# A change to a kernel

A Trainium2 kernel in raw Bass. Each change is traced through the code before it is run; then its result is given, and at the end why.

## The inputs

From the reference program:

~~~python
kernel_name = 'mk_adj_preln_d2_adj_r2_5f3689'
~~~

The reference program's inputs, by name, type and shape:

~~~text
x: float32 [4096, 128]
adj: float32 [4096, 4096]
L0_gnn_weight: float32 [128, 128]
L0_gnn_bias: float32 [128]
L1_gnn_context: float32 [4096, 256]
L1_gnn_W_common: float32 [128, 256]
L1_gnn_w_left: float32 [128]
L1_gnn_b_left: float32 []
L1_gnn_w_right: float32 [128]
L1_gnn_b_right: float32 []
~~~

## The kernel

This version passes the check below. Parts that the changes do not touch are left out, as marked.

~~~python
# ... lines 1 to 3 stand in the diff
F32 = mybir.dt.float32
F16 = mybir.dt.float16
BF16 = mybir.dt.bfloat16
I8 = mybir.dt.int8
ALU = mybir.AluOpType
ACT = mybir.ActivationFunctionType
AX_X = mybir.AxisListType.X
RMAX = bass.bass_isa.ReduceOp.max
P = 128
Q = 32
NQ = P // Q
L = 4
CH = L * P
XSLOTS = 4
# ... lines 18 to 23 stand in the diff
ARTANH_CLIP = 1.0 - 1e-7
LN_EPS = 1e-5
SLOPE = 0.2
SCALE = 4096.0
class Steps:
    def __init__(self, eng, sem, base=0):
        self.eng, self.sem, self.base, self.n = eng, sem, base, 0
    def __call__(self, ins):
        self.n += 1
        ins.then_inc(self.sem, 1)
        self.eng.wait_ge(self.sem, self.base + self.n)
def bass_two_graph_layers(nc, x, adj, weight, bias, context, w_common, w_left, b_left, w_right, b_right, out):
    N, D = x.shape
    C = context.shape[1]
    NK = N // P
    NC = N // CH
    TH = NC * HALVES
    GW = 2 * D + 2
    assert D == P and NC % 2 == 0 and NC >= 4 and w_common.shape == (P, C)
    with ExitStack() as ctx:
        def sb(name, shape, dt):
            return ctx.enter_context(nc.sbuf_tensor(name, shape, dt))
        def sem(name):
            return ctx.enter_context(nc.semaphore(name))
        mask = sb("mask", [P, NC, NK, CH], I8)
        h2_room = sb("h2_room", [P, NK * D * 4], I8)
        phase_1_bytes = NK * D * 4 + XSLOTS * CH * L * 4 + TSLOTS * CH * 4
        phase_2_bytes = 2 * NK * GW * 2 + 3 * 2 * L * CH * 2
        room = sb("room", [P, max(phase_1_bytes, phase_2_bytes) + CH * 4], I8)
        relu_u = sb("relu_u", [P, L, D], F32)
# ... lines 54 to 67 stand in the diff
            for s in shape:
                n *= s
            v = tensor[:, offset:offset + n * size].bitcast(dt)
            if len(shape) == 2:
                v = v.rearrange("p (a b) -> p a b", a=shape[0])
            if len(shape) == 3:
                v = v.rearrange("p (a b c) -> p a b c", a=shape[0], b=shape[1])
            return v
        o = 0
        xt = view(room, o, [NK, D], F32)
        o += NK * D * 4
        loaded = view(room, o, [XSLOTS, L * NQ, L * Q], F32)
        o += XSLOTS * CH * L * 4
        turned = view(room, o, [TSLOTS, CH], F32)
# ... lines 82 to 100 left out
        neg_part = view(h2_room, o, [2, GW], F32)
        o += 2 * GW * 4
        y = view(h2_room, o, [L, D], F32)
        o += L * D * 4
        x1k = view(h2_room, o, [L, D], F32)
        nl = [nl_even, nl_odd]
        scratch = mask[:, :, :, :].rearrange("p c k i -> p (c k i)")
        place = [NK * CH]
        for n, slots in enumerate((pos, neg, pos, neg)):
            slots.append(view(scratch, n * L * CH * 2, [L, CH], BF16))
        def tmp(shape):
            n = 4
            for d in shape:
                n *= d
# ... lines 115 to 138 stand in the diff
        zeroed, ident_made, powers_made = sem("ident_zeroed"), sem("ident_made"), sem("powers_made")
        adj_in = [sem(f"adj_loaded_{s}") for s in range(XSLOTS)]
        block_turned, block_multiplied, half_signed = sem("block_turned"), sem("block_multiplied"), sem("half_signed")
        dve_step, pool_step, weight_heads, weights_summed = (sem("dve_step"), sem("pool_step"), sem("weight_heads"),
# ... lines 143 to 149 stand in the diff
        mx_done, mx_squared, mx_copied = sem("mx_done"), sem("mx_squared"), sem("mx_copied")
        roots_asked, roots_done = sem("roots_asked"), sem("roots_done")
# ... lines 152 to 162 stand in the diff
        shrunk_ready, tanh_ready = sem("shrunk_ready"), sem("tanh_ready")
        xk_loaded, x1_ready, x1_stored = sem("xk_loaded"), sem("x1_ready"), sem("x1_stored")
        var_ready, std_ready, norm2_ready, h2_ready = (sem("var_ready"), sem("std_ready"), sem("norm2_ready"),
# ... lines 166 to 179 left out
        x_l, cx_l = (t.rearrange("(s b l q) d -> l b q s d", b=NQ, l=L, q=Q) for t in (x, context))
# ... lines 181 to 201 left out
        def by_l(t, l, j=None):
            v = t.rearrange("p (s l) d -> p l s d", l=L)[:, l]
            return v if j is None else v[:, j * L:(j + 1) * L]
# ... lines 205 to 207 left out
        groups = [(u // 2, u % 2, [L * s + u // 2 for s in range(L * (u % 2), L * (u % 2) + L)])
                  for u in range(NK // L)]
        NG = len(groups)
        assert NK // L // 2 == L
# ... lines 212 to 221 stand in the diff
                for b in range(NQ):
                    sp.dma_start(os[b], xk[b * Q:(b + 1) * Q]).then_inc(x1_stored, 16)
            def load_x(p):
                if not (isinstance(p, int) and p == 0):
                    sp.wait_ge(x1_stored, p * (16 * NQ))
                    sp.wait_ge(h2_ready, p)
                xs = pick(x_n, p)
                for b in range(NQ):
                    sp.dma_start(xk[b * Q:(b + 1) * Q], xs[b]).then_inc(xk_loaded, 16)
            def load(c, _):
                rows = pick(adj_n, c)
                for g in range(NC):
                    if not (isinstance(c, int) and c == 0 and g < XSLOTS):
                        sp.wait_ge(block_turned, c * NK + L * (g - XSLOTS + 1))
# ... lines 236 to 241 stand in the diff
                        load_x(c - 1)
            chunked(sp, load)
            store_x1(NC - 2)
            load_x(NC - 1)
            def neg_left_row(c, parity):
                sp.dma_start(nl[parity], (nl_dram[c * L:(c + 1) * L] if isinstance(c, int) else
                                          nl_dram[bass.ds(c * L, L)]).rearrange("(a l) p -> a (l p)", a=1)
                             .broadcast_to([P, CH])).then_inc(nl_loaded[parity], 16)
            def rows_out(p):
                os = pick(out_n, p)
                for b in range(NQ):
                    sp.dma_start(x1k[b * Q:(b + 1) * Q], os[b]).then_inc(x1_loaded, 16)
# ... lines 254 to 266 left out
            sp.wait_ge(x1_stored, NC * 16 * NQ)
# ... lines 268 to 273 left out
            rows_out(NC - 2)
            rows_out(NC - 1)
# ... lines 276 to 281 stand in the diff
            pool.wait_ge(zeroed, 1)
            nc.gpsimd.affine_select(out=ident[:], in_=ident[:], compare_op=ALU.not_equal, fill=1.0, base=0,
                                    pattern=[[-1, P]], channel_multiplier=1).then_inc(ident_made, 1)
            pool.dma_start(Wc, w_common).then_inc(context_weights_in, 16)
            for n, w in enumerate((w_left, w_right)):
                pool.dma_start(wlr[:, n:n + 1], w.rearrange("(d a) -> d a", a=1)).then_inc(context_weights_in, 16)
            for n, w in enumerate((b_left, b_right)):
                pool.dma_start(wlr[:, 2 + n:3 + n], w.broadcast_to([P, 1])).then_inc(context_weights_in, 16)
            pool.wait_ge(powers_made, 1)
            inv_root, root = (powers[:, n:n + 1] for n in (0, L))
            def power(dst, src, exponent):
                n = src.shape[1]
                return nc.gpsimd.tensor_tensor(dst, src, exponent.broadcast_to([P, n]), ALU.pow)
            pool.wait_ge(bias_summed, 1)
            power(post[:, 1:2], post[:, 0:1], root)
            power(post[:, 3:4], post[:, 0:1], inv_root).then_inc(bias_powers, 1)
# ... lines 298 to 324 stand in the diff
            pool.wait_ge(weight_cols, 1)
            for g in range(NC):
                ks, place_of = (slice(n * L, n * L + L) for n in (g, (g - 1) % NC))
                scaled, head, rest = h2[:, place_of, :], G[0][:, ks, 0:D], G[0][:, ks, D:2 * D]
# ... lines 329 to 339 left out
            def last_steps(c, parity):
# ... lines 341 to 348 left out
                pool.wait_ge(x1_loaded, c * (16 * NQ) + 16 * NQ)
                nc.gpsimd.tensor_tensor(y, y, x1k, ALU.add).then_inc(y_ready, 1)
            chunked(pool, last_steps)
        @block.tensor
        def _(pe):
            pe.wait_ge(ident_made, 1)
            pe.wait_ge(weights_in, 16 * 3)
            pe.transpose(ps_W[:, 0:P], W_in, ident[:]).then_inc(small_turned, 1)
# ... lines 357 to 367 stand in the diff
                    pe.wait_ge(h_ready, L * (u + 1))
                    if u >= 2:
                        pe.wait_ge(hT_copied, u - 1)
                    for n, k in enumerate(groups[u][2]):
                        mm = pe.transpose(ps_hT[u % 2][:, n * P:(n + 1) * P], h[:, k, :], ident[:])
                    mm.then_inc(hT_turned, 1)
                if u >= 1:
                    t = u - 1
                    pe.wait_ge(hT_copied, t + 1)
                    if t >= 2:
# ... lines 378 to 405 stand in the diff
                    pe.wait_ge(relu_ready, p)
                    pe.wait_ge(u_squared, p)
                for l in range(L):
                    mm = pe.transpose(support[:, l, :], support_T[:, l * P:(l + 1) * P], ident[:])
                mm.then_inc(support_turned, 1)
            def product(c, parity):
                number = isinstance(c, int)
                if not number or c >= 2:
                    pe.wait_ge(support_copied, c - 1)
                for k in range(NK):
                    pe.wait_ge(block_turned, c * NK + k + 1)
                    if number and c == 0:
                        pe.wait_ge(xt_ready, k + 1)
                    pe.matmul(acc[parity], xt[:, k, :], turned[:, k % TSLOTS, :],
# ... lines 420 to 428 stand in the diff
                number = isinstance(c, int)
                for g in range(NC):
                    pe.wait_ge(parts_ready, c * NC + g + 1)
                    for t in range(L):
# ... lines 433 to 439 left out
                        for kk in range(L):
# ... lines 441 to 444 left out
                            for w, part in ((0, neg), (1, pos)):
                                mm = pe.matmul(ps[:, 2 * t + w, 0:GW], part[slot(c, g)][:, kk, t * P:(t + 1) * P],
                                               G[w][:, k, :], start=(k == 0), stop=(k == NK - 1))
                        if g == NC - 1:
                            mm.then_inc(rows_summed, 1)
                        elif t == L - 1:
                            mm.then_inc(parts_used, 1)
            chunked(pe, attend)
        @block.scalar
        def _(act):
# ... lines 455 to 464 stand in the diff
                    act.wait_ge(mx_done, u - 1)
                nc.scalar.activation(hT[:, u % 2, :], ps_hT[u % 2], ACT.Copy).then_inc(hT_copied, 1)
# ... lines 467 to 475 stand in the diff
                    nc.scalar.activation(h[:, k, :], x_in[:, k, :], ACT.Relu, bias=sv[:, 3, k:k + 1],
                                         scale=sv[:, 2, k:k + 1]).then_inc(h_ready, 1)
                if u >= 1:
                    copy_hT(u - 1)
                if u >= 2:
                    copy_mx(u - 2)
# ... lines 482 to 508 stand in the diff
                    act.wait_ge(block_multiplied, p * NK + NK)
                    if not (isinstance(p, int) and p == 0):
                        act.wait_ge(support_turned, p)
                    nc.scalar.activation(support_T[:], acc_of[0], ACT.Copy).then_inc(support_copied, 1)
                def squares():
                    act.wait_ge(relu_ready, p + 1)
                    nc.scalar.activation(sq1, support, ACT.Square).then_inc(u_squared, 1)
                    nc.scalar.activation(sq2, relu_u[:], ACT.Square).then_inc(relu_squared, 1)
                def tanh():
                    act.wait_ge(shrunk_ready, p + 1)
                    nc.scalar.activation(post[:, 28:32], post[:, 24:28], ACT.Tanh).then_inc(tanh_ready, 1)
                def normed():
                    act.wait_ge(norm2_ready, p + 1)
                    if isinstance(p, int) and p == NC - 1:
                        act.wait_ge(rest0_ready, 1)
                    for l in range(L):
                        dst = (h2[:, row + l, :] if isinstance(p, int) else
                               h2[:, bass.ds(row + l, 1), :].rearrange("p o d -> p (o d)"))
                        ins = nc.scalar.activation(dst, xk[:, l, :], ACT.Relu, bias=post[:, 36 + l:37 + l],
                                                   scale=post[:, 48 + l:49 + l])
                    ins.then_inc(h2_ready, 1)
                return {0: copy, 4: squares, 8: tanh, 13: normed}
            acc_of = [None]
            def signs(c, parity):
                number = isinstance(c, int)
# ... lines 534 to 549 stand in the diff
            acc_of[0] = acc[1]
            last = post_steps(NC - 1)
            last[0]()
            last[4]()
            def edges(c, parity):
                number = isinstance(c, int)
                mc = mask[:, c] if number else mask[:, bass.ds(c, 1)].rearrange("p o k i -> p (o k) i")
                for g in range(NC):
                    if number and c == 0:
                        act.wait_ge(h2_ready, g + 1)
                        for k in range(g * L, g * L + L):
                            nc.scalar.activation(G[1][:, k, 0:D], h2[:, k, :], ACT.Copy,
                                                 scale=s1_col[:, k:k + 1]).then_inc(head_ready, 1)
# ... lines 563 to 572 left out
                    nc.scalar.activation(neg[slot(c, g)], mc[:, g * L:(g + 1) * L, :], ACT.Relu,
                                         scale=4.0).then_inc(edges_ready, 1)
# ... lines 575 to 590 left out
            def scale_rows(p):
                for t in range(L):
# ... lines 593 to 595 left out
                    nc.scalar.activation(neg_part[:, t % 2, :], ps[:, 2 * t, 0:GW], ACT.Copy,
                                         scale=cols(b_col, p * L + t, 1)).then_inc(neg_scaled, 1)
# ... lines 598 to 601 left out
        def _(dve):
            v = nc.vector
            step = Steps(dve, dve_step)
            def affine0(l):
                dve.wait_ge(rstd0_ready, l + 1)
                v.scalar_tensor_tensor(out=cols_l(sv[:, 3, :], l), in0=by_l(mv0, l)[:, :, 0], scalar=-1.0,
                                       in1=cols_l(sv[:, 2, :], l), op0=ALU.mult, op1=ALU.mult).then_inc(
                    affine_ready, 1)
            for l in range(L):
                dve.wait_ge(x_in_sem[l], 16 * NQ)
                ks = range(l, NK, L)
# ... lines 613 to 617 left out
                for k in ks:
                    ins = v.bn_aggr(mv0[:, k, :], stats0[:, k, :])
# ... lines 620 to 641 stand in the diff
                    dve.wait_ge(h_squared, u + 1)
                    v.reduce_sum(cols_l(sv[:, 5, :], l, j), by_l(x_in, l, j), AX_X)
                if u >= 2:
                    l, j, ks = groups[u - 2]
# ... lines 646 to 654 stand in the diff
                step(v.tensor_scalar(p, n, cap, None, ALU.min))
                v.tensor_scalar(lo, p, 1.0, None, ALU.add)
                v.tensor_scalar(hi, p, -1.0, 1.0, ALU.mult, ALU.add).then_inc(act_asked, 1)
# ... lines 658 to 663 left out
                dve.wait_ge(act_done, asked)
                step(v.tensor_tensor(lo, lo, hi, ALU.subtract))
                step(v.scalar_tensor_tensor(out=s, in0=lo, scalar=-0.5, in1=s, op0=ALU.mult, op1=ALU.add))
                step(v.tensor_tensor(s, s, m, ALU.mult))
# ... lines 668 to 674 stand in the diff
            step(v.tensor_scalar(P1, sv[:, 11, :], MAX_NORM, None, ALU.min))
            step(v.tensor_tensor(X2, P1, P1, ALU.mult))
            step(v.tensor_tensor(P1, P1, sv[:, 25, :], ALU.mult))
            XY = sv[:, 16, :]
# ... lines 679 to 691 left out
            step(v.tensor_tensor(T2, A, B, ALU.mult))
            step(v.tensor_tensor(T2, T2, MB, ALU.mult))
            step(v.scalar_tensor_tensor(out=T1, in0=T2, scalar=2.0, in1=T1, op0=ALU.mult, op1=ALU.add))
# ... lines 695 to 739 stand in the diff
                chain = Steps(dve, dve_step, p * POST + step.n)
                UI, RN, INV, F, VN, TH_, TF, CO = (post[:, a:b] for a, b in (
                    (8, 12), (12, 16), (16, 20), (20, 24), (24, 28), (28, 32), (32, 36), (56, 60)))
                def relu():
                    dve.wait_ge(support_turned, p + 1)
                    v.tensor_scalar(relu_u[:], support, 0.0, None, ALU.max).then_inc(relu_ready, 1)
                def sums():
                    dve.wait_ge(u_squared, p + 1)
                    v.reduce_sum(post[:, 0:4], sq1, AX_X)
                    dve.wait_ge(relu_squared, p + 1)
                    chain(v.reduce_sum(post[:, 4:8], sq2, AX_X))
                    v.tensor_scalar(post[:, 0:8], post[:, 0:8], MIN_NORM2, None, ALU.max).then_inc(sums_ready, 1)
                def shrink():
                    dve.wait_ge(norms_ready, p + 1)
                    chain(v.tensor_scalar(F, UI, ARTANH_RIM, 1.0, ALU.mult, ALU.min))
                    v.tensor_tensor(VN, F, RN, ALU.mult).then_inc(shrunk_ready, 1)
                def residual():
                    dve.wait_ge(tanh_ready, p + 1)
                    v.reciprocal(INV, VN)
                    chain(v.scalar_tensor_tensor(out=TF, in0=TH_, scalar=MAX_NORM, in1=F, op0=ALU.min, op1=ALU.mult))
                    chain(v.tensor_tensor(CO, TF, INV, ALU.mult))
                    dve.wait_ge(xk_loaded, p * (16 * NQ) + 16 * NQ)
                    for l in range(L):
                        ins = v.scalar_tensor_tensor(out=xk[:, l, :], in0=relu_u[:, l, :], scalar=CO[:, l:l + 1],
                                                     in1=xk[:, l, :], op0=ALU.mult, op1=ALU.add)
                    ins.then_inc(x1_ready, 1)
                def spread():
                    dve.wait_ge(x1_ready, p + 1)
                    for l in range(L):
                        ins = v.bn_stats(stats[:, l, :], xk[:, l, :])
                    chain(ins)
                    v.memset(post[:, 61:62], 0.0)
                    for l in range(L):
                        ins = v.bn_aggr(mv[:, l, :], stats[:, l, :])
                    chain(ins)
                    v.tensor_scalar(post[:, 40:44], mv[:, :, 1], LN_EPS, None, ALU.add).then_inc(var_ready, 1)
                def affine():
                    dve.wait_ge(std_ready, p + 1)
                    if not first:
                        dve.wait_ge(h2_ready, p)
                    v.scalar_tensor_tensor(out=post[:, 36:40], in0=mv[:, :, 0], scalar=-1.0, in1=post[:, 48:52],
                                           op0=ALU.mult, op1=ALU.mult).then_inc(norm2_ready, 1)
                    chain_len[0] = chain.n
                return {6: relu, 10: sums, 14: shrink, 18: residual, 21: spread, 25: affine}
# ... lines 784 to 802 stand in the diff
            last = [f for _, f in sorted(post_steps(NC - 1).items())]
# ... lines 804 to 809 stand in the diff
            dve.wait_ge(weight_heads, 1)
            for w, s_col in ((0, s0_col), (1, s1_col)):
                ins = v.tensor_tensor(G[w][:, :, 2 * D + 1], s_col[:], G[w][:, :, 2 * D], ALU.subtract)
# ... lines 813 to 820 left out
            def split(c, parity):
                number = isinstance(c, int)
# ... lines 823 to 865 left out
def kernel(**inputs):
# ... lines 867 to 871 left out
    arrays, args = {}, []
    for name in _INS:
# ... lines 874 to 877 left out
        args.append(nc.dram_tensor(f"in_{name}_dram", a.shape, _mybir.dt.from_np(a.dtype), kind="ExternalInput").ap())
    for i, (shape, dtype) in enumerate(_OUTS):
        dt = _mybir.dt.from_np(_np.dtype(dtype))
        args.append(nc.dram_tensor(f"out_{i}_dram", shape, dt, kind="ExternalOutput").ap())
# ... lines 882 to 884 left out
~~~

## The check

Each version is built for the chip and then run in the instruction-level simulator with its race detector on. The run must end, and the outputs must be finite and agree with the reference within bounds. A version can fail by a data race, a semaphore race, a deadlock, NaN or inf, wrong values, a read of memory that it has not written, or a refusal by the build. The simulator fills memory that was never written with NaN and refuses most reads of bytes that still belong to an earlier tile. The race detector takes semaphore waits and drains, with what follows from them, as order. Queue order serves between TensorE's matmuls and transposes, except in the row-tile case below; on another engine it does not order a compute instruction's write after an earlier compute instruction's read, whatever the distance. It also counts as data races, when nothing orders them, two engines on one PSUM bank and 32-partition quadrant, reads included; two matmuls from different row tiles of one tiling mode into one bank and quadrant; and two Pool instructions in which different Q7 cores both read or both write the same 16 partitions, the cores being counted from each operand's start partition. A wait on an engine's compute instruction covers its earlier compute instructions. Most reads of SBUF or PSUM bytes last written under another tensor's name are refused, padding included.

## Change 1, to the kernel above

~~~diff
--- before.py
+++ after.py
@@ -1,3 +1,4 @@
+import math
 from contextlib import ExitStack
 import concourse.bass as bass
 from concourse import mybir
@@ -18,6 +19,8 @@
 HB = 2
 HALVES = L // HB
 TSLOTS = 4
+XT_AHEAD = 4
+BESIDE = 8
 MIN_NORM2 = 1e-30
 MAX_NORM = 1.0 - 1e-5
 ARTANH_RIM = 6.103033822758835
@@ -54,14 +57,14 @@
         xk = sb("xk", [P, L, D], F32)
         ident = sb("ident", [P, P], F32)
         r_col = sb("r_col", [P, NK], F32)
-        a_col = sb("a_col", [P, NK], F32)
-        b_col = sb("b_col", [P, NK], F32)
-        s1_col = sb("s1_col", [P, NK], F32)
-        s0_col = sb("s0_col", [P, NK], F32)
+        factors = sb("factors", [P, 4, NK], F32)
+        a_col, b_col, s1_col, s0_col = (factors[:, n, :] for n in range(4))
         post = sb("post", [P, 64], F32)
         stats = sb("stats", [P, L, 6], F32)
         mv = sb("mv", [P, L, 2], F32)
         powers = sb("powers", [P, 2 * L], F32)
+        euler = sb("euler", [P, 1], F32)
+        constants = sb("constants", [P, 3], F32)
         def view(tensor, offset, shape, dt):
             size = {F32: 4, F16: 2, BF16: 2}[dt]
             n = 1
@@ -115,24 +118,21 @@
             place[0] += n
             assert place[0] <= NC * NK * CH
             return view(scratch, place[0] - n, shape, F32)
-        x_in, h, mx, cx = tmp([NK, D]), tmp([NK, D]), tmp([NK, D]), tmp([NK, C])
-        W_in, WT, WTb, b_colv, hb_colv = tmp([D]), tmp([D]), tmp([1]), tmp([1]), tmp([1])
+        cx, v_rows, w_wide, lr, extreme = tmp([NK, C]), tmp([2, C]), tmp([2, P]), tmp([2, NK]), tmp([NK])
+        neg_l, wlr, Wc = tmp([NK]), tmp([4]), tmp([C])
+        x_in, h, mx = tmp([NK, D]), tmp([NK, D]), tmp([NK, D + 1])
+        W_in, WT, b_colv, hb_colv = tmp([D]), tmp([D + 1]), tmp([1]), tmp([1])
         bias_b, hb, b_sq = tmp([D]), tmp([D]), tmp([D])
-        Wc, wlr, vc = tmp([C]), tmp([4]), tmp([2, 2])
-        hT, cxT, fb = tmp([2, L * P]), tmp([2, L * P]), tmp([2, D])
+        hT, fb = tmp([2, L * P]), tmp([XT_AHEAD, D])
         stats0, mv0 = tmp([NK, 6]), tmp([NK, 2])
-        sv = tmp([26, NK])
-        nlT, l_col = tmp([P]), tmp([NK])
+        sv, table_cells = tmp([26, NK]), tmp([5])
+        products = x_in.rearrange("p k d -> p (k d)")[:, 0:BESIDE * C].rearrange("p (k c) -> p k c", c=C)
         ps = ctx.enter_context(nc.psum_tensor("ps", [P, 8, 512], F32))
         acc = [ps[:, 0, :], ps[:, 1, :]]
         support, sq1, sq2 = (ps[:, n, :].rearrange("p (l d) -> p l d", l=L) for n in (5, 6, 7))
         ps_hT = [ps[:, 0, :], ps[:, 1, :]]
-        ps_mx = [ps[:, n, :].rearrange("p (l d) -> p l d", l=L) for n in (2, 3)]
-        ps_mb = ps[:, 4, 0:NK]
-        ps_W, ps_v = ps[:, 5, 0:P + 1], ps[:, 5, P + 4:P + 8]
-        ps_lr = ps[:, 5, 256:256 + 2 * NK]
-        ps_cxT = [ps[:, 6, :], ps[:, 7, :]]
-        ps_nl = ps[:, 4, 128:128 + P]
+        ps_mx = [ps[:, n:n + 2, 0:2 * (D + 1)].rearrange("p n (a d) -> p n a d", a=2) for n in (2, 6)]
+        ps_v, ps_W = ps[:, 4, :], ps[:, 5, 0:P + 1]
         nl_dram = nc.dram_tensor("neg_left", (NK, P), F32, kind="Internal").ap()
         weights_in, context_weights_in = sem("weights_in"), sem("context_weights_in")
         x_in_sem, cx_in = [sem(f"x_loaded_{l}") for l in range(L)], [sem(f"context_loaded_{l}") for l in range(L)]
@@ -143,7 +143,7 @@
                                                             sem("weights_summed"))
         bias_summed, bias_powers, bias_tanh, bias_ready = (sem("bias_summed"), sem("bias_powers"), sem("bias_tanh"),
                                                            sem("bias_ready"))
-        small_turned, wt_copied, wtb_made = sem("small_turned"), sem("wt_copied"), sem("wtb_made")
+        small_turned, wt_copied, w_widened = sem("small_turned"), sem("wt_copied"), sem("w_widened")
         var0_ready, rstd0_ready, affine_ready, h_ready = (sem("var0_ready"), sem("rstd0_ready"), sem("affine_ready"),
                                                           sem("h_ready"))
         hT_turned, hT_copied, h_squared = sem("hT_turned"), sem("hT_copied"), sem("h_squared")
@@ -152,11 +152,8 @@
         act_asked, act_done = sem("act_asked"), sem("act_done")
         tangent_scales, fb_ready, xt_ready = sem("tangent_scales"), sem("fb_ready"), sem("xt_ready")
         v_made, v_copied = sem("v_made"), sem("v_copied")
-        cx_turned, cx_copied, lr_made = sem("context_turned"), sem("context_copied"), sem("lr_made")
-        rmax_part, rmax_all = sem("rmax_part"), sem("rmax_all")
-        nl_ready, nl_turned, nl_copied, nl_stored = (sem("nl_ready"), sem("nl_turned"), sem("nl_copied"),
-                                                     sem("nl_stored"))
-        expo_asked, expo_done = sem("expo_asked"), sem("expo_done")
+        beside_step, rmax_all, nl_stored, factors_ready = (sem("beside_step"), sem("rmax_all"), sem("nl_stored"),
+                                                           sem("factors_ready"))
         support_copied, support_turned = sem("support_copied"), sem("support_turned")
         relu_ready, u_squared, relu_squared = sem("relu_ready"), sem("u_squared"), sem("relu_squared")
         sums_ready, norms_ready = sem("sums_ready"), sem("norms_ready")
@@ -212,10 +209,11 @@
         block = ctx.enter_context(nc.Block())
         @block.sync
         def _(sp):
-            for t, src, into in ((x_in, x_l, x_in_sem), (cx, cx_l, cx_in)):
+            def load_nodes(t, src, into):
                 for l in range(L):
                     for b in range(NQ):
                         sp.dma_start(by_l(t, l)[b * Q:(b + 1) * Q], src[l, b]).then_inc(into[l], 16)
+            load_nodes(x_in, x_l, x_in_sem)
             def store_x1(p):
                 sp.wait_ge(x1_ready, p + 1)
                 os = pick(out_n, p)
@@ -236,6 +234,8 @@
                     for b in range(NQ):
                         sp.dma_start(loaded[b * Q:(b + 1) * Q, g % XSLOTS], rows[g, b]).then_inc(
                             adj_in[g % XSLOTS], 16)
+                    if isinstance(c, int) and c == 0 and g == XSLOTS - 1:
+                        load_nodes(cx, cx_l, cx_in)
                     if g == 1 and not (isinstance(c, int) and c < 2):
                         store_x1(c - 2)
                     if g == 3 and not (isinstance(c, int) and c < 1):
@@ -276,6 +276,9 @@
             sp.wait_ge(out_stored, NC * 16 * NQ)
         @block.gpsimd
         def _(pool):
+            nc.gpsimd.memset(euler[:], math.e)
+            for n, value in enumerate((SLOPE, SCALE, 0.0)):
+                nc.gpsimd.memset(constants[:, n:n + 1], value)
             nc.gpsimd.memset(powers[:, 0:L], -0.5)
             nc.gpsimd.memset(powers[:, L:2 * L], 0.5).then_inc(powers_made, 1)
             nc.gpsimd.memset(ident[:], 0.0).then_inc(zeroed, 1)
@@ -298,27 +301,83 @@
             for l in range(L):
                 pool.wait_ge(var0_ready, l + 1)
                 power(cols_l(sv[:, 2, :], l), cols_l(sv[:, 0, :], l), inv_root).then_inc(rstd0_ready, 1)
-            for u, (l, j, ks) in enumerate(groups):
-                pool.wait_ge(h_ready, L * (u + 1))
-                nc.gpsimd.tensor_tensor(by_l(x_in, l, j), by_l(h, l, j), by_l(h, l, j), ALU.mult).then_inc(h_squared, 1)
-            for n, rows in enumerate((2, 1)):
-                pool.wait_ge(roots_asked, n + 1)
-                ss = sv[:, 5:5 + rows, :].rearrange("p a k -> p (a k)")
-                inv = sv[:, 24:24 + rows, :].rearrange("p a k -> p (a k)")
-                power(inv, ss, inv_root).then_inc(roots_done, 1)
-                pool.wait_ge(roots_done, 2 * n + 1)
-                power(ss, ss, root).then_inc(roots_done, 1)
-            pool.wait_ge(rmax_part, 1)
-            nc.gpsimd.partition_all_reduce(post[:, 63:64], post[:, 62:63], P, RMAX).then_inc(rmax_all, 1)
-            pool.wait_ge(nl_copied, 1)
-            pool.dma_start(nl_dram, nlT[0:NK, :]).then_inc(nl_stored, 16)
+            pool.wait_ge(context_weights_in, 16 * 5)
+            nc.gpsimd.tensor_copy(w_wide, wlr[:, 0:2].unsqueeze(2).broadcast_to([P, 2, P])).then_inc(w_widened, 1)
+            for u in range(NG + 2):
+                if u < NG:
+                    l, j, ks = groups[u]
+                    pool.wait_ge(h_ready, L * (u + 1))
+                    nc.gpsimd.tensor_tensor(by_l(x_in, l, j), by_l(h, l, j), by_l(h, l, j), ALU.mult).then_inc(
+                        h_squared, 1)
+                if u >= 2:
+                    l, j, ks = groups[u - 2]
+                    pool.wait_ge(mx_copied, u - 1)
+                    pool.wait_ge(h_squared, u - 1)
+                    got = by_l(mx, l, j)[:, :, 0:D]
+                    nc.gpsimd.tensor_tensor(by_l(h, l, j), got, got, ALU.mult).then_inc(mx_squared, 1)
+            side = Steps(pool, beside_step)
+            def left_or_right(w, part):
+                ks = slice(part * BESIDE, (part + 1) * BESIDE)
+                if w == 0 and part == 0:
+                    pool.wait_ge(v_copied, 1)
+                    pool.wait_ge(roots_asked, 1)
+                    for l in range(L):
+                        pool.wait_ge(cx_in[l], 16 * NQ)
+                side(nc.gpsimd.tensor_tensor(products, cx[:, ks, :],
+                                             v_rows[:, w, :].unsqueeze(1).broadcast_to([P, BESIDE, C]), ALU.mult))
+                n = C // 2
+                while n:
+                    dst = products[:, :, 0:n] if n > 1 else lr[:, w, ks].unsqueeze(2)
+                    side(nc.gpsimd.tensor_tensor(dst, products[:, :, 0:n], products[:, :, n:2 * n], ALU.add))
+                    n //= 2
+            def exponents():
+                tt = nc.gpsimd.tensor_tensor
+                side(tt(r_col[:], lr[:, 1, :], wlr[:, 3:4].broadcast_to([P, NK]), ALU.add))
+                side(tt(lr[:, 0, :], lr[:, 0, :], wlr[:, 2:3].broadcast_to([P, NK]), ALU.add))
+                side(tt(neg_l, constants[:, 2:3].broadcast_to([P, NK]), lr[:, 0, :], ALU.subtract))
+                pool.dma_start(nl_dram.rearrange("k p -> p k"), neg_l, allow_slow_non_contiguous=True).then_inc(
+                    nl_stored, 16)
+                n, src = NK // 2, r_col[:]
+                while n:
+                    side(tt(extreme[:, 0:n], src[:, 0:n], src[:, n:2 * n], ALU.max))
+                    n, src = n // 2, extreme
+                nc.gpsimd.partition_all_reduce(extreme[:, 1:2], extreme[:, 0:1], P, RMAX).then_inc(rmax_all, 1)
+                pool.wait_ge(rmax_all, 1)
+                R = extreme[:, 1:2].broadcast_to([P, NK])
+                side(tt(a_col, lr[:, 0, :], R, ALU.add))
+                side(tt(s1_col, r_col[:], R, ALU.subtract))
+                side(tt(b_col, a_col, constants[:, 0:1].broadcast_to([P, NK]), ALU.mult))
+                side(tt(s0_col, s1_col, constants[:, 0:1].broadcast_to([P, NK]), ALU.mult))
+                side(tt(lr[:, 0, :], a_col, b_col, ALU.max))
+                side(tt(a_col, a_col, lr[:, 0, :], ALU.subtract))
+                side(tt(b_col, b_col, lr[:, 0, :], ALU.subtract))
+            def exponentials(n):
+                two = factors[:, 2 * n:2 * n + 2, :].rearrange("p a k -> p (a k)")
+                side(nc.gpsimd.tensor_tensor(two, euler[:].broadcast_to([P, 2 * NK]), two, ALU.pow))
+                if n == 1:
+                    nc.gpsimd.tensor_tensor(two, two, constants[:, 1:2].broadcast_to([P, 2 * NK]), ALU.mult).then_inc(
+                        factors_ready, 1)
+                    pool.wait_ge(nl_stored, 16)
+            parts = [(left_or_right, (w, part)) for w in range(2) for part in range(NK // BESIDE)]
+            parts += [(exponents, ()), (exponentials, (0,)), (exponentials, (1,))]
+            def beside(n=1):
+                for _ in range(n):
+                    if parts:
+                        f, args = parts.pop(0)
+                        f(*args)
+            beside(4)
             def norms(p):
                 pool.wait_ge(sums_ready, p + 1)
                 nc.gpsimd.tensor_tensor(post[:, 8:16], post[:, 0:8], powers[:], ALU.pow).then_inc(norms_ready, 1)
             def inverse_std(p):
                 pool.wait_ge(var_ready, p + 1)
                 nc.gpsimd.tensor_tensor(post[:, 48:52], post[:, 40:44], powers[:, 0:L], ALU.pow).then_inc(std_ready, 1)
-            with pool.Fori(0, NC - 1) as p:
+            for p in range(4):
+                norms(p)
+                beside()
+                inverse_std(p)
+                beside()
+            with pool.Fori(4, NC - 1) as p:
                 norms(p)
                 inverse_std(p)
             norms(NC - 1)
@@ -357,11 +416,9 @@
             pe.wait_ge(bias_ready, 1)
             pe.matmul(ps_W[:, P:P + 1], W_in, hb_colv, start=True, stop=True).then_inc(small_turned, 1)
             pe.wait_ge(wt_copied, 1)
-            pe.wait_ge(wtb_made, 1)
-            pe.wait_ge(context_weights_in, 16 * 5)
-            for hf in range(2):
-                mm = pe.matmul(ps_v[:, 2 * hf:2 * hf + 2], Wc[:, hf * P:(hf + 1) * P], wlr[:, 0:2], start=True,
-                               stop=True)
+            pe.wait_ge(w_widened, 1)
+            for w in range(2):
+                mm = pe.matmul(ps_v[:, w * C:(w + 1) * C], w_wide[:, w, :], Wc, start=True, stop=True)
             mm.then_inc(v_made, 1)
             for u in range(NG + 1):
                 if u < NG:
@@ -378,28 +435,8 @@
                         pe.wait_ge(mx_copied, t - 1)
                     for n, k in enumerate(groups[t][2]):
                         lhs = hT[:, t % 2, n * P:(n + 1) * P]
-                        pe.matmul(ps_mx[t % 2][:, n, :], lhs, WT, start=True, stop=True)
-                        mm = pe.matmul(ps_mb[:, k:k + 1], lhs, WTb, start=True, stop=True)
+                        mm = pe.matmul(ps_mx[t % 2][:, n // 2, n % 2, :], lhs, WT, start=True, stop=True)
                     mm.then_inc(mx_done, 1)
-            pe.wait_ge(v_copied, 1)
-            for l in range(L):
-                pe.wait_ge(cx_in[l], 16 * NQ)
-            for u in range(NK // 2 + 1):
-                if u < NK // 2:
-                    if u >= 2:
-                        pe.wait_ge(cx_copied, u - 1)
-                    for n in range(4):
-                        mm = pe.transpose(ps_cxT[u % 2][:, n * P:(n + 1) * P],
-                                          cx[:, 2 * u + n // 2, (n % 2) * P:(n % 2 + 1) * P], ident[:])
-                    mm.then_inc(cx_turned, 1)
-                if u >= 1:
-                    t = u - 1
-                    pe.wait_ge(cx_copied, t + 1)
-                    for n in range(4):
-                        k = 2 * t + n // 2
-                        mm = pe.matmul(ps_lr[:, 2 * k:2 * k + 2], cxT[:, t % 2, n * P:(n + 1) * P],
-                                       vc[:, n % 2, :], start=(n % 2 == 0), stop=(n % 2 == 1))
-            mm.then_inc(lr_made, 1)
             def turn_support(p):
                 pe.wait_ge(support_copied, p + 1)
                 if not (isinstance(p, int) and p == 0):
@@ -420,9 +457,6 @@
                               start=(k == 0), stop=(k == NK - 1)).then_inc(block_multiplied, 1)
                     if k == 4 and not (number and c == 0):
                         turn_support(c - 1)
-                    if k == 8 and number and c == 0:
-                        pe.wait_ge(nl_ready, 1)
-                        pe.transpose(ps_nl[0:NK, :], sv[:, 23, :], ident[:]).then_inc(nl_turned, 1)
             chunked(pe, product)
             turn_support(NC - 1)
             def attend(c, parity):
@@ -455,10 +489,10 @@
             act.dma_start(W_in, weight).then_inc(weights_in, 16)
             act.dma_start(b_colv, bias.rearrange("(d a) -> d a", a=1)).then_inc(weights_in, 16)
             act.dma_start(bias_b, bias.rearrange("(a d) -> a d", a=1).broadcast_to([P, D])).then_inc(weights_in, 16)
-            act.wait_ge(small_turned, 1)
-            nc.scalar.activation(WT, ps_W[:, 0:P], ACT.Copy).then_inc(wt_copied, 1)
             act.wait_ge(bias_powers, 1)
             nc.scalar.activation(post[:, 2:3], post[:, 1:2], ACT.Tanh).then_inc(bias_tanh, 1)
+            act.wait_ge(small_turned, 2)
+            nc.scalar.activation(WT, ps_W, ACT.Copy).then_inc(wt_copied, 1)
             def copy_hT(u):
                 act.wait_ge(hT_turned, u + 1)
                 if u >= 2:
@@ -467,9 +501,8 @@
             def copy_mx(u):
                 l, j, ks = groups[u]
                 act.wait_ge(mx_done, u + 1)
-                act.wait_ge(h_squared, u + 1)
-                nc.scalar.activation(by_l(h, l, j), ps_mx[u % 2], ACT.Square).then_inc(mx_squared, 1)
-                nc.scalar.activation(by_l(mx, l, j), ps_mx[u % 2], ACT.Copy).then_inc(mx_copied, 1)
+                nc.scalar.activation(by_l(mx, l, j).rearrange("p (n a) d -> p n a d", a=2), ps_mx[u % 2],
+                                     ACT.Copy).then_inc(mx_copied, 1)
             for u, (l, j, ks) in enumerate(groups):
                 act.wait_ge(affine_ready, l + 1)
                 for k in ks:
@@ -482,27 +515,24 @@
             copy_hT(NG - 1)
             copy_mx(NG - 2)
             copy_mx(NG - 1)
-            def copy_cx(u):
-                act.wait_ge(cx_turned, u + 1)
-                nc.scalar.activation(cxT[:, u % 2, :], ps_cxT[u % 2], ACT.Copy).then_inc(cx_copied, 1)
             act.wait_ge(v_made, 1)
-            nc.scalar.activation(vc.rearrange("p a b -> p (a b)"), ps_v, ACT.Copy).then_inc(v_copied, 1)
-            todo = list(range(NK // 2))
-            def some_cx(n):
-                for _ in range(n):
-                    copy_cx(todo.pop(0))
-            some_cx(4)
-            for n, (fn, row, rows) in enumerate(((ACT.Ln, 8, 2), (ACT.Tanh, 11, 1), (ACT.Ln, 8, 2))):
-                act.wait_ge(act_asked, n + 1)
-                nc.scalar.activation(sv[:, row:row + rows, :], sv[:, row:row + rows, :], fn).then_inc(act_done, 1)
-                if n < 2:
-                    some_cx(2 if n == 0 else 8)
-            some_cx(len(todo))
+            nc.scalar.activation(v_rows.rearrange("p a b -> p (a b)"), ps_v, ACT.Copy).then_inc(v_copied, 1)
+            act.wait_ge(powers_made, 1)
+            for n, (asked, count, fn, row, rows, done) in enumerate((
+                    (roots_asked, 1, ACT.Sqrt, 5, 2, roots_done), (act_asked, 1, ACT.Ln, 8, 2, act_done),
+                    (act_asked, 2, ACT.Tanh, 11, 1, act_done), (roots_asked, 2, ACT.Sqrt, 5, 1, roots_done),
+                    (act_asked, 3, ACT.Ln, 8, 2, act_done))):
+                nc.scalar.activation(table_cells[:, n:n + 1], powers[:, L:L + 1], fn)
+                act.wait_ge(asked, count)
+                nc.scalar.activation(sv[:, row:row + rows, :], sv[:, row:row + rows, :], fn).then_inc(done, 1)
+            def bias_part(k):
+                if k >= XT_AHEAD:
+                    act.wait_ge(xt_ready, k - XT_AHEAD + 1)
+                nc.scalar.activation(fb[:, k % XT_AHEAD, :], hb, ACT.Copy, scale=sv[:, 14, k:k + 1]).then_inc(
+                    fb_ready, 1)
             act.wait_ge(tangent_scales, 1)
-            for k in range(NK):
-                if k >= 2:
-                    act.wait_ge(xt_ready, k - 1)
-                nc.scalar.activation(fb[:, k % 2, :], hb, ACT.Copy, scale=sv[:, 14, k:k + 1]).then_inc(fb_ready, 1)
+            for k in range(XT_AHEAD):
+                bias_part(k)
             def post_steps(p):
                 row = p * L
                 def copy():
@@ -534,16 +564,14 @@
                 acc_of[0] = acc[1 - parity]
                 steps = {} if number and c == 0 else post_steps(c - 1)
                 mc = mask[:, c] if number else mask[:, bass.ds(c, 1)].rearrange("p o k i -> p (o k) i")
-                if number and c == 1:
-                    act.wait_ge(nl_stored, 16)
                 for half in range(TH):
                     act.wait_ge(block_turned, c * NK + HB * (half + 1))
                     slots = half % HALVES * HB
                     nc.scalar.activation(mc[:, half * HB:(half + 1) * HB, :], turned[:, slots:slots + HB, :],
                                          ACT.Sign).then_inc(half_signed, 1)
-                    if number and c == 0 and half == 8:
-                        act.wait_ge(expo_asked, 1)
-                        nc.scalar.activation(sv[:, 16:20, :], sv[:, 16:20, :], ACT.Exp).then_inc(expo_done, 1)
+                    if number and c == 0:
+                        for k in range(XT_AHEAD + half * HB, min(NK, XT_AHEAD + (half + 1) * HB)):
+                            bias_part(k)
                     if half in steps:
                         steps[half]()
             chunked(act, signs)
@@ -620,22 +648,33 @@
                 step(ins)
                 v.tensor_scalar(cols_l(sv[:, 0, :], l), by_l(mv0, l)[:, :, 1], LN_EPS, None, ALU.add).then_inc(
                     var0_ready, 1)
+                if l == 1:
+                    dve.wait_ge(bias_tanh, 1)
+                    step(v.scalar_tensor_tensor(out=post[:, 4:5], in0=post[:, 2:3], scalar=MAX_NORM,
+                                                in1=post[:, 3:4], op0=ALU.min, op1=ALU.mult))
+                    v.tensor_scalar(hb_colv, b_colv, post[:, 4:5], None, ALU.mult).then_inc(bias_ready, 1)
                 if l == 0:
                     dve.wait_ge(weights_in, 16 * 3)
                     step(v.tensor_tensor(b_sq, bias_b, bias_b, ALU.mult))
                     step(v.reduce_sum(post[:, 0:1], b_sq, AX_X))
                     v.tensor_scalar(post[:, 0:1], post[:, 0:1], MIN_NORM2, None, ALU.max).then_inc(bias_summed, 1)
             affine0(L - 1)
-            dve.wait_ge(bias_tanh, 1)
-            step(v.scalar_tensor_tensor(out=post[:, 4:5], in0=post[:, 2:3], scalar=MAX_NORM, in1=post[:, 3:4],
-                                        op0=ALU.min, op1=ALU.mult))
-            v.tensor_scalar(hb_colv, b_colv, post[:, 4:5], None, ALU.mult).then_inc(bias_ready, 1)
             step(v.tensor_scalar(hb, bias_b, post[:, 4:5], None, ALU.mult))
             step(v.tensor_tensor(b_sq, hb, hb, ALU.mult))
             step(v.reduce_sum(post[:, 5:6], b_sq, AX_X))
             b2 = post[:, 5:6]
-            dve.wait_ge(small_turned, 2)
-            v.tensor_copy(WTb, ps_W[:, P:P + 1]).then_inc(wtb_made, 1)
+            def turn_block(c, k):
+                g, l = k // L, k % L
+                if l == 0:
+                    dve.wait_ge(adj_in[g % XSLOTS], c * (16 * NQ * NC // XSLOTS) + 16 * NQ * (g // XSLOTS + 1))
+                if not (isinstance(c, int) and c == 0 and k < TSLOTS):
+                    dve.wait_ge(block_multiplied, c * NK + k - TSLOTS + 1)
+                    if k % HB == 0:
+                        dve.wait_ge(half_signed, c * TH + (k - TSLOTS) // HB + 1)
+                v.transpose(
+                    turned[:, k % TSLOTS, :].rearrange("p (l b i) -> p b l i", l=L, b=NQ),
+                    loaded[:, g % XSLOTS, :, l * Q:(l + 1) * Q].rearrange("p (b l) q -> p b l q", b=NQ)).then_inc(
+                    block_turned, 1)
             for u in range(NG + 2):
                 if u < NG:
                     l, j, ks = groups[u]
@@ -646,9 +685,8 @@
                     dve.wait_ge(mx_squared, u - 1)
                     ins = v.reduce_sum(cols_l(sv[:, 6, :], l, j), by_l(h, l, j), AX_X)
             step(ins)
-            dve.wait_ge(mx_done, NG)
-            step(v.tensor_copy(sv[:, 7, :], ps_mb))
-            HN, MN, MB, P1, X2, T1, T2 = (sv[:, n, :] for n in (5, 6, 7, 10, 12, 13, 14))
+            HN, MN, P1, X2, T1, T2 = (sv[:, n, :] for n in (5, 6, 10, 12, 13, 14))
+            MB = mx[:, :, D]
             def artanh_over(n, inv, dst, cap, asked):
                 lo, hi = sv[:, 8, :], sv[:, 9, :]
                 p, q, s, m = sv[:, 15, :], sv[:, 20, :], sv[:, 21, :], sv[:, 22, :]
@@ -668,7 +706,10 @@
                 step(v.scalar_tensor_tensor(out=lo, in0=lo, scalar=0.5, in1=s, op0=ALU.mult, op1=ALU.add))
                 step(v.tensor_tensor(dst, lo, inv, ALU.mult))
             v.tensor_scalar(sv[:, 5:7, :], sv[:, 5:7, :], MIN_NORM2, None, ALU.max).then_inc(roots_asked, 1)
-            dve.wait_ge(roots_done, 2)
+            for k in range(TSLOTS):
+                turn_block(0, k)
+            dve.wait_ge(roots_done, 1)
+            step(v.reciprocal(sv[:, 24:26, :], sv[:, 5:7, :]))
             artanh_over(HN, sv[:, 24, :], T1, ARTANH_CLIP, 1)
             v.tensor_tensor(sv[:, 11, :], T1, MN, ALU.mult).then_inc(act_asked, 1)
             dve.wait_ge(act_done, 2)
@@ -695,45 +736,16 @@
             step(v.tensor_tensor(T2, B, B, ALU.mult))
             step(v.scalar_tensor_tensor(out=HN, in0=T2, scalar=b2, in1=T1, op0=ALU.mult, op1=ALU.add))
             v.tensor_scalar(HN, HN, MIN_NORM2, None, ALU.max).then_inc(roots_asked, 1)
-            dve.wait_ge(roots_done, 4)
+            dve.wait_ge(roots_done, 2)
+            step(v.reciprocal(sv[:, 24, :], HN))
             artanh_over(HN, sv[:, 24, :], T1, MAX_NORM, 3)
             v.tensor_tensor(T2, B, T1, ALU.mult)
             v.tensor_tensor(T1, A, T1, ALU.mult).then_inc(tangent_scales, 1)
             dve.wait_ge(tangent_scales, 1)
-            for k in range(NK):
+            def tangent(k):
                 dve.wait_ge(fb_ready, k + 1)
-                if k == 0:
-                    dve.wait_ge(mx_copied, NC)
-                v.scalar_tensor_tensor(out=xt[:, k, :], in0=mx[:, k, :], scalar=T1[:, k:k + 1], in1=fb[:, k % 2, :],
-                                       op0=ALU.mult, op1=ALU.add).then_inc(xt_ready, 1)
-            E1, E0, EA, EB = (sv[:, n, :] for n in (16, 17, 18, 19))
-            R = post[:, 63:64]
-            def left_right():
-                lr = ps_lr.rearrange("p (k w) -> p w k", w=2)
-                dve.wait_ge(lr_made, 1)
-                dve.wait_ge(context_weights_in, 16 * 5)
-                v.tensor_scalar(r_col[:], lr[:, 1], wlr[:, 3:4], None, ALU.add)
-                step(v.tensor_scalar(l_col, lr[:, 0], wlr[:, 2:3], None, ALU.add))
-                v.tensor_scalar(sv[:, 23, :], l_col, -1.0, None, ALU.mult).then_inc(nl_ready, 1)
-                v.reduce_max(post[:, 62:63], r_col[:], AX_X).then_inc(rmax_part, 1)
-            def exponents():
-                dve.wait_ge(nl_turned, 1)
-                v.tensor_copy(nlT[0:NK, :], ps_nl[0:NK, :]).then_inc(nl_copied, 1)
-                dve.wait_ge(rmax_all, 1)
-                v.tensor_scalar(EA, l_col, R, None, ALU.add)
-                step(v.tensor_scalar(E1, r_col[:], R, None, ALU.subtract))
-                v.tensor_scalar(E0, E1, SLOPE, None, ALU.mult)
-                step(v.tensor_scalar(EB, EA, SLOPE, None, ALU.mult))
-                step(v.tensor_tensor(sv[:, 13, :], EA, EB, ALU.max))
-                v.tensor_tensor(EA, EA, sv[:, 13, :], ALU.subtract)
-                v.tensor_tensor(EB, EB, sv[:, 13, :], ALU.subtract).then_inc(expo_asked, 1)
-            def weights():
-                dve.wait_ge(expo_done, 1)
-                v.tensor_copy(a_col[:], EA)
-                v.tensor_copy(b_col[:], EB)
-                v.tensor_scalar(s1_col[:], E1, SCALE, None, ALU.mult)
-                step(v.tensor_scalar(s0_col[:], E0, SCALE, None, ALU.mult))
-            at_chunk_0 = {4: left_right, 12: exponents, 24: weights}
+                v.scalar_tensor_tensor(out=xt[:, k, :], in0=mx[:, k, 0:D], scalar=T1[:, k:k + 1],
+                                       in1=fb[:, k % XT_AHEAD, :], op0=ALU.mult, op1=ALU.add).then_inc(xt_ready, 1)
             POST = 6
             def post_steps(p):
                 first = isinstance(p, int) and p == 0
@@ -784,19 +796,12 @@
             chain_len = [0]
             def turn(c, parity):
                 number = isinstance(c, int)
-                steps = at_chunk_0 if number and c == 0 else post_steps(c - 1)
+                steps = {} if number and c == 0 else post_steps(c - 1)
                 for k in range(NK):
-                    g, l = k // L, k % L
-                    if l == 0:
-                        dve.wait_ge(adj_in[g % XSLOTS], c * (16 * NQ * NC // XSLOTS) + 16 * NQ * (g // XSLOTS + 1))
                     if not (number and c == 0 and k < TSLOTS):
-                        dve.wait_ge(block_multiplied, c * NK + k - TSLOTS + 1)
-                        if k % HB == 0:
-                            dve.wait_ge(half_signed, c * TH + (k - TSLOTS) // HB + 1)
-                    v.transpose(
-                        turned[:, k % TSLOTS, :].rearrange("p (l b i) -> p b l i", l=L, b=NQ),
-                        loaded[:, g % XSLOTS, :, l * Q:(l + 1) * Q].rearrange("p (b l) q -> p b l q", b=NQ)).then_inc(
-                        block_turned, 1)
+                        turn_block(c, k)
+                    if number and c == 0:
+                        tangent(k)
                     if k in steps:
                         steps[k]()
             chunked(dve, turn)
@@ -804,6 +809,7 @@
             last.pop(0)()
             last.pop(0)()
             dve.wait_ge(block_multiplied, NC * NK)
+            dve.wait_ge(factors_ready, 1)
             for w, s_col in ((0, s0_col), (1, s1_col)):
                 ins = v.tensor_copy(G[w][:, :, 2 * D], s_col[:])
             ins.then_inc(weight_heads, 1)
~~~

### Trace

1. Hunks in diff order.
 - Head: `XT_AHEAD = 4`, `BESIDE = 8`, `import math`.
 - Tensors: `factors` replaces four columns; `euler` and `constants` are new.
 - Scratch over `mask`: `cx, v_rows, w_wide, lr, extreme`, then `neg_l, wlr, Wc`, now come first, then `x_in, h, mx` and the rest. `products` is a view of `x_in`. `ps_mx` moves to bank pairs 2-3 and 6-7, `ps_v` to bank 4.
 - Semaphores: `w_widened`, `beside_step`, `factors_ready` enter; `cx_turned`, `cx_copied`, `nl_ready`, `nl_turned`, `nl_copied` and the expo ones leave.
 - SP: `cx` loads come after the fourth adjacency load.
 - Pool: memsets, `w_wide`, squares of `mx`, `left_or_right`, `exponents` and `exponentials`, spread over `beside()` calls.
 - PE: two wide matmuls replace the cx transposes; the `nl` transpose goes.
 - ACT: WT copy of 129 columns, Sqrt on ACT, `bias_part`; the chunk-1 wait on `nl_stored` and the Exp are removed.
 - DVE: bias step at l == 1, `turn_block` early, `tangent` in chunk 0, `at_chunk_0` removed, a wait on `factors_ready`.

2. Sizes. `assert NK // L // 2 == L` gives NK = 32, so N = 4096 and NC = 8, TH = 16. The old `hf in range(2)` gives C = 256. `mask` holds 8 * 32 * 512 = 131072 bytes per partition, 16384 per chunk. `place = [NK * CH]` starts scratch at 16384, the first byte of chunk 1, and `place[0] += n` with `view(scratch, place[0] - n, ...)` ascends. `cx` takes 32 * 256 * 4 = 32768 bytes: 16384 to 49152, chunks 1 and 2. `v_rows` to 51200, `w_wide` to 52224, `lr` to 52480, `extreme` to 52608, `neg_l` to 52736, `wlr` to 52752, `Wc` to 53776; `x_in` to 70160, in chunks 3 and 4. `h` ends at 86544, `mx` at 103056. The remainder is about 13 KB and stays under 131072, so the assert holds.

3. PSUM. Do the new `ps_mx` views fit? Each bank holds 2 * 129 = 258 fp32 columns, and each matmul writes 129 columns of one bank. No other bank-6/7 user is left at that stage after the cx transposes go; `sq1`, `sq2` and the matmuls of `attend` belong to later steps. `ps_v` writes columns 0:256 and 256:512 of bank 4, each a single start/stop matmul; the second clears bits, not data, which the PSUM page of the Trainium skill allows where nothing accumulates. This closes.

4. Could the early bias chain hang? DVE at l == 0 posts `bias_summed`; Pool raises `bias_powers`; ACT raises `bias_tanh`; DVE at l == 1 raises `bias_ready`; PE raises `small_turned` to 2; ACT then copies WT. No party waits on a later item, and the copied column D of WT supplies MB.

5. Chunk 0 interplay of `bias_part` and `tangent`. ACT makes fb 0 to 3. DVE turned blocks 0 to 3 before. k = 0: `tangent(0)` needs `fb_ready` 1. k = 4: `block_multiplied` 1 needs `xt_ready` 1, already given; `half_signed` 1 needs `block_turned` 2. ACT after half 0 does bias parts 4 and 5, waiting for `xt_ready` 1 and 2. Middle, half 7: parts 18 and 19 wait for `xt_ready` 15 and 16; DVE reaches tangent 15 after block 15, needing `half_signed` up to 6. Last, half 13: parts 30 and 31. No cycle. The fb slot k % 4 is reused only after `xt_ready` k - 3.

6. Roots. ACT Sqrt on rows 5:7 waits `roots_asked` 1 and posts `roots_done` 1; DVE then takes the reciprocal. The second round has values 2 and 2. Table cells read `powers`, covered by `powers_made`. The order on ACT (Sqrt, Ln, Tanh, Sqrt, Ln) matches DVE's requests.

7. Pool arithmetic. `left_or_right` folds 256 products: n = 128 down to 1, the last into `lr`. Each goes through `side`, a wait. `products` overwrites `x_in` only after `roots_asked` 1, which follows DVE's sums of squares. `exponents`: max folding 16, 8, 4, 2, 1 leaves the partition maximum in `extreme[:, 0:1]`. Operands are all SBUF. These are sound in themselves.

8. When does Pool run these, against the mask writes? Parts: four for w = 0, four for w = 1, then three. `beside(4)` runs w = 0. Then, in `for p in range(4)`: `norms(0)`, part (1,0); `inverse_std(0)`, part (1,1); `norms(1)`, part (1,2); `inverse_std(1)`, part (1,3); then exponents after `norms(2)`.
 `norms(0)` waits `sums_ready` 1, posted by `sums` at DVE k = 10 of chunk 1. To get there DVE waited, at k = 10, `half_signed` >= 16 + (10 - 4) // 2 + 1 = 20, so ACT has signed halves 0 to 3 of chunk 1: `mc[:, 0:8, :]`, bytes 16384 to 20480. Part (1,0) then reads `cx[:, 0:8, :]`, bytes 16384 to 24576. The first half is certainly destroyed.

9. Is any wait left that holds ACT back? `signs` waits only for `block_turned` before the Sign into `mc`. The removed `if number and c == 1: act.wait_ge(nl_stored, 16)` was the hold before chunk 1, and nothing replaces it. Halves 5 to 7 of chunk 1 write bytes 21504 to 24576, which part (1,0) reads too, with no edge: ACT's first dependence on Pool past that part goes through `std_ready` 1, at half 13. Even the w = 0 parts before `norms(0)` have no edge to ACT's chunk-1 half 0.

10. Does the trouble end there? Part (1,2) reads `cx[:, 16:24, :]`, bytes 32768 to 40960, in chunk 2 after `sums_ready` 2, with the same overlap. `exponents` runs in chunk 3 on `lr` at 52224, inside chunk 3's mask. `wlr` lies there also. Moving `cx` low and spreading the parts late works against itself.

11. Tail: DVE now waits `factors_ready`, posted in the p = 3 trip or before the Fori; that count is met. The lines of `chunked` are left out, but the counters `c * NK` show ascending chunks.

12. Weighing: the build steps examined close and no hang appears. The overlap of Pool's reads of `cx` with ACT's Sign writes into `mask[:, 1]` is unordered on every schedule, so the race detector should report it ahead of the wrong attention values that would also follow. Forecast: a data race on the scratch bytes in `mask`.

Verdict before the run: it fails with a data race (chance of passing: 4 in 100).

### Result

The version was refused by the build.

~~~text
AssertionError: tensor_tensor on nc.gpsimd: max with in0 dt.float32, in1 dt.float32 and out dt.float32 has no Pool-engine datapath: with a floating-point out the Pool engine runs only pow, or add, subtract and mult on floating-point inputs (neuron-cc: NCC_IBIR766 "the Pool engine only supports pow/add/subtract/mult for float TensorTensor", or NCC_IXCG966 / NCC_IXCG083 when in0 is a 32- or 64-bit integer); use nc.vector.tensor_tensor
  line 277, in bass_two_graph_layers: @block.gpsimd
  line 377, in _: beside()
  line 367, in beside: f(*args)
  line 342, in exponents: side(tt(extreme[:, 0:n], src[:, 0:n], src[:, n:2 * n], ALU.max))
~~~

## Trying a fix

The build refuses `ALU.max` on fp32 inside `exponents`: Pool's `tensor_tensor` has only pow, add, subtract and mult there. Line 342 is the fold; `tt(lr[:, 0, :], a_col, b_col, ALU.max)` is the same slip. A repair can build a maximum from permitted operations: half of a + b + |a - b|, the modulus being a square raised to 0.5. That keeps the work on Pool, without handshakes into DVE's loop.
Steps 8 to 10 name a second fault behind it: `cx` starts at 16384, in `mask[:, 1]`, yet Pool reads it during chunks 1 to 3. `inverse_std(p)` orders earlier Pool work before half 13 of chunk p + 1, so tiles used until `inverse_std(2)` belong at or above 65536, and `neg_l`, awaited before `inverse_std(3)`, at or above 81920. Allocating the late tiles last supplies this.

~~~diff
--- before.py
+++ after.py
@@ -119,7 +119,5 @@
             assert place[0] <= NC * NK * CH
             return view(scratch, place[0] - n, shape, F32)
-        cx, v_rows, w_wide, lr, extreme = tmp([NK, C]), tmp([2, C]), tmp([2, P]), tmp([2, NK]), tmp([NK])
-        neg_l, wlr, Wc = tmp([NK]), tmp([4]), tmp([C])
-        x_in, h, mx = tmp([NK, D]), tmp([NK, D]), tmp([NK, D + 1])
+        h, mx = tmp([NK, D]), tmp([NK, D + 1])
         W_in, WT, b_colv, hb_colv = tmp([D]), tmp([D + 1]), tmp([1]), tmp([1])
         bias_b, hb, b_sq = tmp([D]), tmp([D]), tmp([D])
@@ -127,4 +125,6 @@
         stats0, mv0 = tmp([NK, 6]), tmp([NK, 2])
         sv, table_cells = tmp([26, NK]), tmp([5])
+        w_wide, Wc, cx, x_in = tmp([2, P]), tmp([C]), tmp([NK, C]), tmp([NK, D])
+        v_rows, lr, extreme, neg_l, wlr = tmp([2, C]), tmp([2, NK]), tmp([NK]), tmp([NK]), tmp([4])
         products = x_in.rearrange("p k d -> p (k d)")[:, 0:BESIDE * C].rearrange("p (k c) -> p k c", c=C)
         ps = ctx.enter_context(nc.psum_tensor("ps", [P, 8, 512], F32))
@@ -333,4 +333,12 @@
             def exponents():
                 tt = nc.gpsimd.tensor_tensor
+                def greater(dst, a, b, n):
+                    gap, half = lr[:, 1, 0:n], powers[:, L:L + 1].broadcast_to([P, n])
+                    side(tt(gap, a, b, ALU.subtract))
+                    side(tt(gap, gap, gap, ALU.mult))
+                    side(tt(gap, gap, half, ALU.pow))
+                    side(tt(dst, a, b, ALU.add))
+                    side(tt(dst, dst, gap, ALU.add))
+                    side(tt(dst, dst, half, ALU.mult))
                 side(tt(r_col[:], lr[:, 1, :], wlr[:, 3:4].broadcast_to([P, NK]), ALU.add))
                 side(tt(lr[:, 0, :], lr[:, 0, :], wlr[:, 2:3].broadcast_to([P, NK]), ALU.add))
@@ -340,5 +348,5 @@
                 n, src = NK // 2, r_col[:]
                 while n:
-                    side(tt(extreme[:, 0:n], src[:, 0:n], src[:, n:2 * n], ALU.max))
+                    greater(extreme[:, 0:n], src[:, 0:n], src[:, n:2 * n], n)
                     n, src = n // 2, extreme
                 nc.gpsimd.partition_all_reduce(extreme[:, 1:2], extreme[:, 0:1], P, RMAX).then_inc(rmax_all, 1)
@@ -349,5 +357,5 @@
                 side(tt(b_col, a_col, constants[:, 0:1].broadcast_to([P, NK]), ALU.mult))
                 side(tt(s0_col, s1_col, constants[:, 0:1].broadcast_to([P, NK]), ALU.mult))
-                side(tt(lr[:, 0, :], a_col, b_col, ALU.max))
+                greater(lr[:, 0, :], a_col, b_col, NK)
                 side(tt(a_col, a_col, lr[:, 0, :], ALU.subtract))
                 side(tt(b_col, b_col, lr[:, 0, :], ALU.subtract))
~~~

Only permitted Pool operations remain, and rounding in either maximum cancels, since each is a common shift. `lr[:, 1]` is free once `r_col` exists. Scratch still totals 99760 bytes and ends at 116144. `cx` now spans 64416 to 97184; its few bytes in chunk 3 are read only by part 0, ordered through `std_ready`. `products` starts at 97184 and `neg_l` lies in chunk 7. The main risk is a refusal in the PE, ACT or DVE blocks, which had not been built. Chance of passing: 77 in 100.

The patched version passed the check.

The run confirms that the build accepts the arithmetic form of both maxima and that the whole check passes; the patched version was not run on a chip. The patch cures the build fault without added waits between engines. It gives up the low placement of `cx` and spends five more Pool instructions per maximum, each with Pool's own wait from `side`. No run tested the reordered scratch alone, so the need for it rests on steps 8 to 10 and on the ascending chunk order, since `chunked` is left out.

## Why change 1 failed

The rule comes from the refusal itself: with a floating-point out, a Pool `tensor_tensor` runs pow, or add, subtract and mult on floating-point inputs. Before the change both maxima were on the Vector engine, as `v.reduce_max` and a `v.tensor_tensor` with `ALU.max`, where the rule does not apply.

The overlap in scratch rests on another rule: bytes of `mask` may be reused once the last read or write of the tile there is ordered before the Sign. Before the change ACT's waits on `cx_turned` in `copy_cx` supplied that order for PE's reads of `cx`, and the removed wait on `nl_stored` supplied it for the DMA that reads `nlT`. In change 1 Pool reads `cx`, and ACT has no wait that covers those reads before its chunk-1 Sign writes.

On a chip. The build refuses this version, so no program exists and nothing reaches a chip.

The trace in hindsight. Step 7 went wrong. It closed the fold with "Operands are all SBUF. These are sound in themselves." It tested memory and values, not whether Pool's `tensor_tensor` has a float `ALU.max`. The printed code gave a hint: the other Pool `tensor_tensor` calls shown use pow, add, subtract or mult, and the two maxima are the exceptions. Step 12's "the build steps examined close" rests on that gap, so its verdict named a race where the build refused first.

Steps 8 to 10 recount correctly on the printed lines, but no run reported that race, because the build stopped first. The patched version does not have it: `cx` covers 64416 to 97184, and `lr` starts at 115616 in chunk 7. Part (1,0) alone among the late parts reads the bytes of `cx` in chunk 3, and it ends before `inverse_std(0)`. Pool's last reads of `cx` end before `norms(2)`, and those of `lr` before `inverse_std(2)`, ahead of half 13 of chunk 3.

To carry over. When a change moves float arithmetic from the Vector engine to Pool, check the ALU operation of each `tensor_tensor` against what Pool accepts (pow, add, subtract, mult), before tracing its values or its order.
